# A change to a kernel

A Trainium2 kernel in Tile. Each change is traced through the code before it is run; then its result is given, and at the end why.

## The kernel

This version passes the check below. Parts that the changes do not touch are left out, as marked.

~~~python
from contextlib import ExitStack
import numpy as np
import concourse.bacc as bacc
import concourse.bass as bass
import concourse.tile as tile
from concourse import mybir
from concourse._compat import with_exitstack
from concourse.bass_utils import run_bass_kernel_spmd
from concourse.masks import make_causal_mask, make_identity
F32 = mybir.dt.float32
F16 = mybir.dt.float16
F32R = mybir.dt.float32r
BF16 = mybir.dt.bfloat16
FP8 = mybir.dt.float8e4
I32 = mybir.dt.int32
AF = mybir.ActivationFunctionType
ALU = mybir.AluOpType
AX = mybir.AxisListType
P = 128
C = 256
CK = C // P
BLK = 512
TT = BLK // P
D0 = 64
NH = 16
DK = 16
HG = 4
NG = NH // HG
# ... lines 29 to 57 stand in the diff
    tc: tile.TileContext,
    x_in: bass.AP,
    wqk0T: bass.AP,
    bqk0: bass.AP,
    wv0T: bass.AP,
    bv0: bass.AP,
    wo0T: bass.AP,
    bo0: bass.AP,
    wfT: bass.AP,
    bf: bass.AP,
    wqkv1T: bass.AP,
    wo1T: bass.AP,
    wrT: bass.AP,
    wkT: bass.AP,
    wvT: bass.AP,
    mu: bass.AP,
    cosd: bass.AP,
    sind: bass.AP,
    out: bass.AP,
):
    nc = tc.nc
    B, T, _ = x_in.shape
    NB = T // BLK
    PSUM = bass.MemoryType.PSUM
    const = ctx.enter_context(tc.tile_pool(name="const", bufs=1))
# ... lines 83 to 89 stand in the diff
    ident_b = const.tile([P, P], BF16, name="ident_b")
    make_identity(nc, ident_b)
    ident_h = const.tile([P, P], F16, name="ident_h")
    make_identity(nc, ident_h)
    mask_b = const.tile([P, P], BF16, name="mask_b")
    make_causal_mask(nc, mask_b, mask_val=NEG)
    maskT_b = const.tile([P, P], BF16, name="maskT_b")
    nc.gpsimd.memset(maskT_b, 0.0)
    nc.gpsimd.affine_select(
        out=maskT_b, in_=maskT_b, pattern=[[1, P]], compare_op=ALU.is_ge,
        fill=NEG, base=0, channel_multiplier=-1,
    )
    mhalf = const.tile([P, TT], F32, name="mhalf")
    nc.gpsimd.memset(mhalf, -0.5)
    def load_w(ap, name, cols):
        t = const.tile([P, CK, cols], F32, name=name)
        nc.sync.dma_start(t, ap.rearrange("(k p) n -> p k n", p=P))
        return t
    def load_row(ap, name, cols):
        t = const.tile([P, cols], F32, name=name)
        nc.sync.dma_start(t, ap.partition_broadcast(P))
        return t
    def load_x(b, qb):
        t = work.tile([P, TT, C], F32, tag="x", name=f"x_{b}_{qb}", bufs=3)
        nc.sync.dma_start(
            t, x_in[b, qb * BLK : (qb + 1) * BLK, :].rearrange("(t p) c -> p t c", p=P)
        )
        return t
    order = [(b, qb) for b in range(B) for qb in range(NB)]
    xs = {order[0]: load_x(*order[0])}
    wqk0 = load_w(wqk0T, "wqk0", 4 * D0)
    wv0 = load_w(wv0T, "wv0", D0)
# ... lines 122 to 133 stand in the diff
    wk = load_w(wkT, "wk", C)
    wv = load_w(wvT, "wv", C)
    mu_sb = const.tile([P, 2, CK], F32, name="mu_sb")
    nc.sync.dma_start(mu_sb, mu)
    omu_sb = const.tile([P, 2, CK], F32, name="omu_sb")
    nc.vector.tensor_scalar(omu_sb, mu_sb, -1.0, 1.0, ALU.mult, ALU.add)
    cos_sb = const.tile([P, T // P, DK // 2], F32, name="cos_sb")
    nc.sync.dma_start(cos_sb, cosd)
    sin_sb = const.tile([P, T // P, DK // 2], F32, name="sin_sb")
    nc.sync.dma_start(sin_sb, sind)
    nsin_sb = const.tile([P, T // P, DK // 2], F32, name="nsin_sb")
    nc.vector.tensor_scalar_mul(nsin_sb, sin_sb, -1.0)
    wf16 = const.tile([P, CK, C], F16, name="wf16")
    wcf, wce, wcm = (
        work.tile([P, CK * C], F32, tag="w2", name=f"wc{i}", bufs=W2) for i in range(3)
    )
    nc.sync.dma_start(
        wcf.rearrange("p (k n) -> p k n", k=CK), wfT.rearrange("(k p) n -> p k n", p=P)
    )
    nc.vector.tensor_scalar(wcf, wcf, 448.0, -448.0, ALU.min, ALU.max)
    nc.vector.tensor_scalar(
        wce.bitcast(I32), wcf.bitcast(I32), 0x7F800000, None, ALU.bitwise_and
    )
    nc.vector.tensor_scalar(wcm, wce, 2.0**-6, 1.5 * 2.0**20, ALU.max, ALU.mult)
    nc.vector.tensor_tensor(wcf, wcf, wcm, ALU.add)
    nc.vector.tensor_tensor(
        wf16.rearrange("p k n -> p (k n)"), wcf, wcm, ALU.subtract
    )
    pads = []
    for i in range(3):
        t = const.tile([P, TT, HG, SLOT], F32R, name=f"pad{i}")
        nc.gpsimd.memset(t.bitcast(F32), 0.0)
        pads.append(t)
    ones = const.tile([P, P], F32R, name="ones")
# ... lines 168 to 226 stand in the diff
                pt[:, t * P : (t + 1) * P],
                pad[:, t, :, :].rearrange("p h s -> p (h s)").bitcast(F32), ident,
            )
        sh = work.tile([P, BLK], F32R, tag="sh", name=name, bufs=3)
# ... lines 231 to 264 stand in the diff
        va = kv.tile([P, TT, D0 + 1], F32, tag="v0", name=f"v_{tag}", bufs=NB)
        nc.vector.tensor_tensor(
            va[:, :, :D0],
            pv[:, : TT * D0].rearrange("p (t d) -> p t d", t=TT),
            bv_bc[:, None, :].to_broadcast([P, TT, D0]),
            ALU.add,
# ... lines 271 to 343 stand in the diff
                rs = small.tile([P, 1], F32, tag="rs0", name=f"rs_{tag}_{t}")
                nc.vector.reciprocal(rs, o[:, C : C + 1])
# ... lines 346 to 547 stand in the diff
        nat = pt.rearrange("p (t h s) -> p t h s", t=TT, h=HG)
        rs = small.tile([P, TT, HG], F32, tag="rs1", name=f"rs_{tag}")
        nc.vector.reciprocal(rs, nat[:, :, :, DK])
        nc.vector.tensor_tensor(
            cn[:, :, g * HG * DK : (g + 1) * HG * DK].rearrange("p t (h d) -> p t h d", h=HG),
            nat[:, :, :, :DK],
# ... lines 554 to 676 stand in the diff
    )
    ang = np.outer(np.arange(T, dtype=np.float32), theta.astype(np.float32))
    lay = lambda a: np.ascontiguousarray(
        a.astype(np.float32).reshape(T // P, P, DK // 2).transpose(1, 0, 2)
    )
    return lay(np.cos(ang)), lay(np.sin(ang))
def kernel(**inputs):
    a = {n: np.asarray(v) for n, v in inputs.items()}
    x = a["L0_attn_y_all"]
    B, T, _ = x.shape
    cos, sin = _rope_tables(T)
    def T_(*names):
        return np.concatenate([a[n].T for n in names], axis=1)
    cols = lambda v: v.reshape(CK, P).T
    given = {
        "x": x,
        "wqk0T": T_("L0_attn_Wq", "L0_attn_Wq", "L0_attn_Wk", "L0_attn_Wk"),
        "bqk0": np.stack(
            [np.concatenate([a[n], a[n]]) for n in ("L0_attn_bq", "L0_attn_bk")], axis=1
# ... lines 696 to 699 left out
        "bo0": a["L0_attn_bo"],
        "wfT": T_("L0_ffn_weight"),
        "bf": a["L0_ffn_bias"],
        "wqkv1T": T_("L1_attn_W_Q", "L1_attn_W_K", "L1_attn_W_V"),
        "wo1T": T_("L1_attn_W_O"),
        "wrT": T_("L1_ffn_W_r"),
        "wkT": T_("L1_ffn_W_k"),
        "wvT": T_("L1_ffn_W_v"),
        "mu": np.stack([cols(a["L1_ffn_mu_r"]), cols(a["L1_ffn_mu_k"])], axis=1),
        "cosd": cos,
        "sind": sin,
    }
    nc = bacc.Bacc("TRN2", target_bir_lowering=False, num_devices=1)
    arrays, args = {}, []
    for name, v in given.items():
        v = np.ascontiguousarray(v)
        arrays[f"in_{name}"] = v
        args.append(
            nc.dram_tensor(
                f"in_{name}", v.shape, mybir.dt.from_np(v.dtype), kind="ExternalInput"
# ... lines 720 to 726 stand in the diff
~~~

## The check

Each version is built for the chip and then run in the instruction-level simulator with its race detector on. The run must end, and the outputs must be finite and agree with the reference within bounds. A version can fail by a data race, a semaphore race, a deadlock, NaN or inf, wrong values, a read of memory that it has not written, or a refusal by the build. The simulator fills memory that was never written with NaN and refuses most reads of bytes that still belong to an earlier tile. Tile gives a tile its slot at its first write; tiles of one tag take their slots in the order in which the code first writes them, while other ready work may be reordered; a deadlock over slots is found when the kernel is built.

## Change 1, to the kernel above

~~~diff
--- before.py
+++ after.py
@@ -29,29 +29,15 @@
 SLOT = 32
 LN_EPS = 1e-5
 NEG = -1e30
-W2, W4, PT = 8, 5, 4
-def weave(main, *sides):
-    gen, n = main
-    done = [0] * len(sides)
-    live = [True] * len(sides)
-    step = 0
-    for _ in gen:
-        step += 1
-        for i, (g, m, over) in enumerate(sides):
-            want = -(-m * step // max(over, 1))
-            while live[i] and done[i] < want:
-                try:
-                    next(g)
-                except StopIteration:
-                    live[i] = False
-                done[i] += 1
-    for i, (g, _, _) in enumerate(sides):
-        if live[i]:
-            for _ in g:
-                pass
-def chain(*gens):
-    for g in gens:
-        yield from g
+W2, W4, PT = 10, 4, 4
+def turns(*gens):
+    live = list(gens)
+    while live:
+        for g in list(live):
+            try:
+                yield next(g)
+            except StopIteration:
+                live.remove(g)
 @with_exitstack
 def seq_kernel(
     ctx: ExitStack,
@@ -83,7 +69,7 @@
     kv = ctx.enter_context(tc.tile_pool(name="kv", bufs=NB + 1))
     work = ctx.enter_context(tc.tile_pool(name="work", bufs=2))
     small = ctx.enter_context(tc.tile_pool(name="small", bufs=4))
-    ps = ctx.enter_context(tc.tile_pool(name="ps", bufs=3, space=PSUM))
+    ps = ctx.enter_context(tc.tile_pool(name="ps", bufs=6, space=PSUM))
     pav = ctx.enter_context(tc.tile_pool(name="pav", bufs=2, space=PSUM))
     ident = const.tile([P, P], F32, name="ident")
     make_identity(nc, ident)
@@ -122,12 +108,12 @@
     bqk = const.tile([P, 2], F32, name="bqk")
     nc.sync.dma_start(bqk, bqk0)
     bv_bc = load_row(bv0, "bv_bc", D0)
-    bo_bc = load_row(bo0, "bo_bc", C)
     bf_bc = load_row(bf, "bf_bc", C)
     wo0 = const.tile([D0 + 1, C + 1], F32, name="wo0")
     nc.gpsimd.memset(wo0, 0.0)
     nc.gpsimd.memset(wo0[D0 : D0 + 1, C : C + 1], 1.0)
     nc.sync.dma_start(wo0[:D0, :C], wo0T)
+    nc.sync.dma_start(wo0[D0 : D0 + 1, :C], bo0.rearrange("(o c) -> o c", o=1))
     wqkv1 = load_w(wqkv1T, "wqkv1", 3 * C)
     wo1 = load_w(wo1T, "wo1", C)
     wr = load_w(wrT, "wr", C)
@@ -168,59 +154,76 @@
     nc.gpsimd.memset(ones.bitcast(F32), 0.0)
     for h in range(HG):
         nc.gpsimd.memset(ones[h * SLOT : h * SLOT + 2, :].bitcast(F32), 1.0)
-    def sc_tile(name, dtype=F32):
-        return ps.tile([P, 2, BLK], dtype, tag="sc", name=name)
-    def bank(name):
+    parts = []
+    for src, name in ((ident_b, "ident_p"), (mask_b, "mask_p"), (maskT_b, "maskT_p")):
+        t = const.tile([P, HG, P], BF16, name=name)
+        for h in range(HG):
+            for v in range(HG):
+                nc.sync.dma_start(
+                    t[h * SLOT : (h + 1) * SLOT, v, :], src[v * SLOT : (v + 1) * SLOT, :]
+                )
+        parts.append(t)
+    ident_p, mask_p, maskT_p = parts
+    def bank(name, dtype=F32):
+        cols = BLK * (2 if dtype == F16 else 1)
+        return ps.tile([P, cols], dtype, tag="sc", name=name)
+    def avbank(name):
         return pav.tile([P, BLK], F32, tag="av", name=name)
-    def half(name, dtype=F32):
+    def w2(name, dtype=F32):
         return work.tile([P, BLK], dtype, tag="w2", name=name, bufs=W2)
-    def layernorm(x, dst, tag):
-        mv = small.tile([P, TT, 2], F32, tag="mv", name=f"mv_{tag}")
-        for t in range(TT):
-            st = small.tile([P, 6], F32, tag="st", name=f"st_{tag}_{t}")
-            nc.vector.bn_stats(st, x[:, t, :])
-            nc.vector.bn_aggr(mv[:, t, :], st)
-            if t == 1:
-                yield
-        v = small.tile([P, TT], F32, tag="v", name=f"v_{tag}")
-        nc.gpsimd.tensor_scalar(v, mv[:, :, 1], LN_EPS, None, ALU.add)
-        y = small.tile([P, TT], F32, tag="y", name=f"y_{tag}")
-        nc.gpsimd.tensor_tensor(y, v, mhalf, ALU.pow)
-        yield
-        for t in range(TT):
-            nc.vector.tensor_scalar(
-                dst[:, t, :], x[:, t, :], mv[:, t, 0:1], y[:, t : t + 1],
-                ALU.subtract, ALU.mult, saturate=False,
-            )
-            if t == 1:
-                yield
-        yield
-    def transposed(src, dst, tag):
-        pt = sc_tile(f"pt_{tag}")
-        for k in range(CK):
-            for t in range(TT):
-                nc.tensor.transpose(
-                    pt[:, k, t * P : (t + 1) * P], src[:, t, k * P : (k + 1) * P], ident
-                )
-        nc.vector.tensor_copy(dst[:, 0, :], pt[:, 0, :])
-        nc.scalar.copy(dst[:, 1, :], pt[:, 1, :])
-        yield
-    def w4(name, dtype=F32):
-        return work.tile([P, CK * BLK], dtype, tag="w4", name=name, bufs=W4)
+    def w2n(name):
+        return w2(name).rearrange("p (t c) -> p t c", t=2)
+    def w4(name, more=0):
+        return work.tile([P, CK * (BLK + more)], F32, tag="w4", name=name, bufs=W4)
     def w4n(name):
         return w4(name).rearrange("p (t c) -> p t c", t=TT)
     def w4t(name):
         return w4(name).rearrange("p (k n) -> p k n", k=CK)
+    HALF = BLK // 2
+    def stats(x, hf, tag):
+        mv = small.tile([P, 2, 2], F32, tag="mv", name=f"mv_{tag}_{hf}")
+        for j in range(2):
+            st = small.tile([P, 6], F32, tag="st", name=f"st_{tag}_{hf}_{j}")
+            nc.vector.bn_stats(st, x[:, 2 * hf + j, :])
+            nc.vector.bn_aggr(mv[:, j, :], st)
+        v = small.tile([P, 2], F32, tag="v", name=f"v_{tag}_{hf}")
+        nc.gpsimd.tensor_scalar(v, mv[:, :, 1], LN_EPS, None, ALU.add)
+        y = small.tile([P, 2], F32, tag="y", name=f"y_{tag}_{hf}")
+        nc.gpsimd.tensor_tensor(y, v, mhalf[:, :2], ALU.pow)
+        return mv, y
+    def normalize(x, hf, my, dst):
+        mv, y = my
+        for j in range(2):
+            nc.vector.tensor_scalar(
+                dst[:, j, :], x[:, 2 * hf + j, :], mv[:, j, 0:1], y[:, j : j + 1],
+                ALU.subtract, ALU.mult, saturate=False,
+            )
+    def transpose(src, dst, name, copy):
+        pt = bank(f"pt_{name}")
+        for k in range(CK):
+            for j in range(2):
+                at = k * HALF + j * P
+                nc.tensor.transpose(pt[:, at : at + P], src[:, j, k * P : (k + 1) * P], ident)
+        copy(dst, pt.rearrange("p (k n) -> p k n", k=CK))
     def token_mm(dst, lhsT, w, t):
         for k in range(CK):
             nc.tensor.matmul(
                 dst, lhsT[:, k, t * P : (t + 1) * P], w[:, k, :],
                 start=(k == 0), stop=(k == CK - 1),
             )
-    def shift_rows(nm, pad, heads, name):
+    def normal_T(x, dst, hf, tag, copy):
+        my = stats(x, hf, tag)
+        yield 0.5
+        xn = w2n(f"xn_{tag}_{hf}")
+        normalize(x, hf, my, xn)
+        yield 0.5
+        transpose(xn, dst[:, :, hf * HALF : (hf + 1) * HALF], f"{tag}_{hf}", copy)
+        yield 0.6
+    def shift_pads(nm, pad, heads):
         hi, lo = pad[:, :, :heads, 0], pad[:, :, :heads, 1]
         nc.vector.tensor_copy(hi, nm)
         nc.vector.tensor_tensor(lo, nm, hi.bitcast(F32), ALU.subtract)
+    def shift_rows(pad, name):
         pt = bank(f"pt_{name}")
         for t in range(TT):
             nc.tensor.transpose(
@@ -231,34 +234,31 @@
         nc.scalar.copy(sh, pt)
         return sh
     kT0, v0 = {}, {}
-    def l0_attention(b, qb, x):
+    def layer0(b, qb, x):
         tag = f"a0_{b}_{qb}"
-        xn = w4n(f"xn_{tag}")
-        yield from layernorm(x, xn, tag)
-        for t in range(TT):
-            nc.gpsimd.tensor_tensor(x[:, t, :], x[:, t, :], bo_bc, ALU.add)
         xT = w4t(f"xT_{tag}")
-        yield from transposed(xn, xT, tag)
-        pq = sc_tile(f"pq_{tag}")
+        yield from turns(
+            normal_T(x, xT, 0, tag, nc.scalar.copy),
+            normal_T(x, xT, 1, tag, nc.vector.tensor_copy),
+        )
+        kT = kv.tile([P, BLK], F32R, tag="kT0", name=f"kT_{tag}", bufs=NB)
+        qh = w2(f"qh_{tag}", F32R)
+        ql = w2(f"ql_{tag}", F32R)
         for i in range(2):
+            pq = bank(f"pq_{tag}_{i}")
             for k in range(CK):
                 nc.tensor.matmul(
-                    pq[:, i, :], wqk0[:, k, i * P : (i + 1) * P], xT[:, k, :],
+                    pq, wqk0[:, k, i * P : (i + 1) * P], xT[:, k, :],
                     start=(k == 0), stop=(k == CK - 1),
                 )
-        qh = half(f"qh_{tag}", F32R)
-        nc.scalar.activation(qh, pq[:, 0, :], AF.Identity, bias=bqk[:, 0:1])
-        ql = half(f"ql_{tag}", F32R)
-        nc.vector.scalar_tensor_tensor(
-            ql, pq[:, 0, :], bqk[:, 0:1], qh.bitcast(F32), ALU.add, ALU.subtract
-        )
-        kT = kv.tile([P, BLK], F32R, tag="kT0", name=f"kT_{tag}", bufs=NB)
-        nc.scalar.activation(kT, pq[:, 1, :], AF.Identity, bias=bqk[:, 1:2])
-        nc.vector.scalar_tensor_tensor(
-            kT[D0:, :], pq[D0:, 1, :], bqk[D0:, 1:2], kT[D0:, :].bitcast(F32),
-            ALU.add, ALU.subtract,
-        )
-        yield
+            hi = (qh, kT)[i]
+            lo, r = ((ql, slice(0, P)), (kT, slice(D0, P)))[i]
+            nc.scalar.activation(hi, pq, AF.Identity, bias=bqk[:, i : i + 1])
+            nc.vector.scalar_tensor_tensor(
+                lo[r, :], pq[r, :], bqk[r, i : i + 1], hi[r, :].bitcast(F32),
+                ALU.add, ALU.subtract,
+            )
+            yield 1.8
         pv = bank(f"pv_{tag}")
         for t in range(TT):
             token_mm(pv[:, t * D0 : (t + 1) * D0], xT, wv0, t)
@@ -271,73 +271,64 @@
         )
         nc.gpsimd.memset(va[:, :, D0 : D0 + 1], 1.0)
         kT0[qb], v0[qb] = kT, va
-        yield
+        yield 1.8
         mx = small.tile([P, TT, NB], F32, tag="mx0", name=f"mx_{tag}")
         for t in range(TT):
-            for kb0 in range(0, qb + 1, 2):
-                sc = sc_tile(f"m_{tag}_{t}_{kb0}")
-                for kb in range(kb0, min(kb0 + 2, qb + 1)):
-                    w = BLK if kb < qb else (t + 1) * P
-                    for q in (qh, ql):
-                        nc.tensor.matmul(
-                            sc[:, kb - kb0, :w], q[:, t * P : (t + 1) * P], kT0[kb][:, :w],
-                            start=(q is qh), stop=(kb < qb and q is ql),
-                        )
-                    if kb == qb:
-                        nc.tensor.matmul(
-                            sc[:, kb - kb0, w - P : w], ident_b, mask_b,
-                            start=False, stop=True,
-                        )
-                    nc.vector.reduce_max(mx[:, t, kb : kb + 1], sc[:, kb - kb0, :w], axis=AX.X)
-                yield
+            for kb in range(qb + 1):
+                sc = bank(f"m_{tag}_{t}_{kb}")
+                w = BLK if kb < qb else (t + 1) * P
+                for q in (qh, ql):
+                    nc.tensor.matmul(
+                        sc[:, :w], q[:, t * P : (t + 1) * P], kT0[kb][:, :w],
+                        start=(q is qh), stop=(kb < qb and q is ql),
+                    )
+                if kb == qb:
+                    nc.tensor.matmul(sc[:, w - P : w], ident_b, mask_b, start=False, stop=True)
+                nc.vector.reduce_max(mx[:, t, kb : kb + 1], sc[:, :w], axis=AX.X)
+                if kb % 2 or kb == qb:
+                    yield 0.6 * (1 + kb % 2)
         nm = small.tile([P, TT], F32, tag="nm0", name=f"nm_{tag}")
         nc.vector.tensor_reduce(nm, mx[:, :, : qb + 1], AX.X, ALU.max, negate=True)
-        sh = shift_rows(nm[:, :, None], pads[2], 1, f"sh_{tag}")
-        yield
-        av = bank(f"av_{tag}")
+        shift_pads(nm[:, :, None], pads[2], 1)
+        yield 0.3
+        sh = shift_rows(pads[2], f"sh_{tag}")
+        yield 0.5
+        av = avbank(f"av_{tag}")
         nkt = (qb + 1) * TT
-        def weights(kts):
-            sc = sc_tile(f"s_{tag}_{kts[0]}")
-            pT = work.tile([P, 2, BLK], F32, tag="pT", name=f"p_{tag}_{kts[0]}", bufs=PT)
-            c0s = [max(kt - qb * TT, 0) * P for kt in kts]
-            for j, (kt, c0) in enumerate(zip(kts, c0s)):
+        last = None
+        for kt in range(nkt + 1):
+            now = None
+            if kt < nkt:
+                sc = bank(f"s_{tag}_{kt}")
+                pT = w2(f"p_{tag}_{kt}")
+                c0 = max(kt - qb * TT, 0) * P
                 keys = kT0[kt // TT][:, (kt % TT) * P : (kt % TT + 1) * P]
-                nc.tensor.matmul(sc[:, j, c0:], keys, qh[:, c0:], start=True, stop=False)
-                nc.tensor.matmul(sc[:, j, c0:], keys, ql[:, c0:], start=False, stop=False)
-                last = kt < qb * TT
-                nc.tensor.matmul(sc[:, j, c0:], ones, sh[:, c0:], start=False, stop=last)
-                if not last:
+                nc.tensor.matmul(sc[:, c0:], keys, qh[:, c0:], start=True, stop=False)
+                nc.tensor.matmul(sc[:, c0:], keys, ql[:, c0:], start=False, stop=False)
+                diag = kt >= qb * TT
+                nc.tensor.matmul(sc[:, c0:], ones, sh[:, c0:], start=False, stop=not diag)
+                if diag:
                     nc.tensor.matmul(
-                        sc[:, j, c0 : c0 + P], ident_b, maskT_b, start=False, stop=True
+                        sc[:, c0 : c0 + P], ident_b, maskT_b, start=False, stop=True
                     )
-            if kts[0] < qb * TT:
-                nc.scalar.activation(pT, sc, AF.Exp, scale=D0**-0.5)
-            else:
-                for j, c0 in enumerate(c0s):
-                    nc.scalar.activation(pT[:, j, c0:], sc[:, j, c0:], AF.Exp, scale=D0**-0.5)
-            return pT, c0s
-        def weighted(kts, pT, c0s):
-            for j, (kt, c0) in enumerate(zip(kts, c0s)):
+                nc.scalar.activation(pT[:, c0:], sc[:, c0:], AF.Exp, scale=D0**-0.5)
+                now = (kt, pT, c0)
+            if last is not None:
+                k, p, c = last
                 nc.tensor.matmul(
-                    av[: D0 + 1, c0:], v0[kt // TT][:, kt % TT, :], pT[:, j, c0:],
-                    start=(kt == 0), stop=(kt == nkt - 1),
-                )
-        last = None
-        for kt in range(0, nkt, 2):
-            kts = (kt, kt + 1)
-            now = (kts, *weights(kts))
-            if last is not None:
-                weighted(*last)
+                    av[: D0 + 1, c:], v0[k // TT][:, k % TT, :], p[:, c:],
+                    start=(k == 0), stop=(k == nkt - 1),
+                )
             last = now
-            yield
-        weighted(*last)
-        cx = half(f"cx_{tag}")[: D0 + 1, :]
+            yield 1.6
+        cx = w2(f"cx_{tag}")[: D0 + 1, :]
         nc.scalar.copy(cx, av[: D0 + 1, :])
-        yield
-        for t0 in range(0, TT, 2):
-            po = sc_tile(f"po_{tag}_{t0}")
-            for t in (t0, t0 + 1):
-                o = po[:, t - t0, :]
+        yield 0.4
+        qhT = work.tile([P, CK, BLK], F16, tag="w2", name=f"qhT_{tag}", bufs=W2)
+        def rest(hf):
+            t2 = slice(2 * hf, 2 * hf + 2)
+            for t in range(2 * hf, 2 * hf + 2):
+                o = bank(f"po_{tag}_{t}")
                 nc.tensor.matmul(
                     o[:, : C + 1], cx[:, t * P : (t + 1) * P], wo0, start=True, stop=True
                 )
@@ -346,202 +337,213 @@
                 nc.vector.scalar_tensor_tensor(
                     x[:, t, :], o[:, :C], rs, x[:, t, :], ALU.mult, ALU.add
                 )
-            yield
-    def l0_ffn(b, qb, x):
-        tag = f"f0_{b}_{qb}"
-        q8 = work.tile([P, TT, C], FP8, tag="q8", name=f"q8_{tag}", bufs=1)
-        yield from layernorm(x, q8, tag)
-        qh = work.tile([P, TT, C], F16, tag="w2", name=f"qh_{tag}", bufs=W2)
-        nc.gpsimd.tensor_copy(qh, q8)
-        for t in range(TT):
-            nc.gpsimd.tensor_tensor(x[:, t, :], x[:, t, :], bf_bc, ALU.add)
-        yield
-        pt = sc_tile(f"pt_{tag}", F16)
-        for k in range(CK):
-            for t in range(TT):
-                nc.tensor.transpose(
-                    pt[:, k, t * P : (t + 1) * P], qh[:, t, k * P : (k + 1) * P], ident_h
-                )
-        qhT = work.tile([P, CK, BLK], F16, tag="w2", name=f"qhT_{tag}", bufs=W2)
-        nc.vector.tensor_copy(qhT, pt)
-        yield
-        po = sc_tile(f"po_{tag}")
-        for t in range(TT):
-            token_mm(po[:, t // 2, (t % 2) * C : (t % 2 + 1) * C], qhT, wf16, t)
-        oh = work.tile([P, TT * C], F16, tag="w2", name=f"oh_{tag}", bufs=W2)
-        nc.scalar.copy(oh, po.rearrange("p a n -> p (a n)"))
-        nc.gpsimd.tensor_tensor(
-            x.rearrange("p t c -> p (t c)"), x.rearrange("p t c -> p (t c)"), oh, ALU.add
-        )
-        yield
+            my = stats(x, hf, f"f{tag}")
+            yield 1.0
+            q8 = work.tile([P, 2, C], FP8, tag="q8", name=f"q8_{tag}_{hf}", bufs=2)
+            normalize(x, hf, my, q8)
+            q16 = work.tile([P, 2, C], F16, tag="h16", name=f"q16_{tag}_{hf}", bufs=3)
+            nc.gpsimd.tensor_copy(q16, q8)
+            nc.gpsimd.tensor_tensor(
+                x[:, t2, :], x[:, t2, :], bf_bc[:, None, :].to_broadcast([P, 2, C]), ALU.add
+            )
+            yield 0.5
+            pt = bank(f"ptf_{tag}_{hf}", F16)
+            for k in range(CK):
+                for j in range(2):
+                    at = k * HALF + j * P
+                    nc.tensor.transpose(
+                        pt[:, at : at + P], q16[:, j, k * P : (k + 1) * P], ident_h
+                    )
+            nc.vector.tensor_copy(
+                qhT[:, :, hf * HALF : (hf + 1) * HALF],
+                pt[:, :BLK].rearrange("p (k n) -> p k n", k=CK),
+            )
+            yield 0.5
+            po = bank(f"pof_{tag}_{hf}")
+            for j in range(2):
+                token_mm(po[:, j * C : (j + 1) * C], qhT, wf16, 2 * hf + j)
+            oh = work.tile([P, 2 * C], F16, tag="h16", name=f"oh_{tag}_{hf}", bufs=3)
+            nc.scalar.copy(oh, po)
+            xf = x[:, t2, :].rearrange("p t c -> p (t c)")
+            nc.gpsimd.tensor_tensor(xf, xf, oh, ALU.add)
+            yield 0.6
+        yield from turns(rest(0), rest(1))
     kT1, v1, q1 = {}, {}, {}
     VW = NH * (DK + 1) + SLOT - DK - 1
-    def l1_project(b, qb, x):
+    def project1(b, qb, x):
         tag = f"a1_{b}_{qb}"
-        xn = w4n(f"xn_{tag}")
-        yield from layernorm(x, xn, tag)
         xT = w4t(f"xT_{tag}")
-        yield from transposed(xn, xT, tag)
-        kT = kv.tile([P, NG, BLK], F32R, tag="kT1", name=f"kT_{tag}")
+        yield from turns(
+            normal_T(x, xT, 0, tag, nc.scalar.copy),
+            normal_T(x, xT, 1, tag, nc.vector.tensor_copy),
+        )
         va = kv.tile([P, TT, VW], F32, tag="v1", name=f"v_{tag}")
         nc.gpsimd.memset(va, 1.0)
-        kT1[b, qb], v1[b, qb] = kT, va
-        qs = [
-            [
-                work.tile([P, 2, BLK], F32R, tag="qT1", name=f"q{n}_{tag}_{g}", bufs=6)
-                for n in "hl"
-            ]
-            for g in range(0, NG, 2)
-        ]
-        q1[b, qb] = qs
+        v1[b, qb] = va
         H2 = DK // 2
-        for t in range(TT):
+        roped = {}
+        def project(t):
             it = qb * TT + t
-            cols = slice(t * P, (t + 1) * P)
-            pq = sc_tile(f"pq_{tag}_{t}")
-            token_mm(pq[:, 0, :], xT, wqkv1[:, :, : 2 * C], t)
-            token_mm(pq[:, 1, :C], xT, wqkv1[:, :, 2 * C :], t)
-            qk = half(f"qk_{tag}_{t}")
-            nc.scalar.copy(qk, pq[:, 0, :])
+            pq = bank(f"pq_{tag}_{t}")
+            token_mm(pq, xT, wqkv1[:, :, : 2 * C], t)
+            pv = bank(f"pv_{tag}_{t}")
+            token_mm(pv[:, :C], xT, wqkv1[:, :, 2 * C :], t)
+            qk = w2(f"qk_{tag}_{t}")
+            nc.scalar.copy(qk, pq)
             nc.scalar.copy(
                 va[:, t, : NH * (DK + 1)].rearrange("p (h d) -> p h d", h=NH)[:, :, :DK],
-                pq[:, 1, :C].rearrange("p (h d) -> p h d", h=NH),
-            )
-            yield
-            ra = half(f"ra_{tag}_{t}")
-            nc.gpsimd.tensor_tensor(
-                ra.rearrange("p (h d) -> p h d", d=H2), qk.rearrange("p (h d) -> p h d", d=H2),
-                cos_sb[:, it : it + 1, :].to_broadcast([P, 4 * NH, H2]), ALU.mult,
+                pv[:, :C].rearrange("p (h d) -> p h d", h=NH),
             )
             qk2 = qk.rearrange("p (h z d) -> p h z d", z=2, d=H2)
-            rb = half(f"rb_{tag}_{t}")
+            rb = w2(f"rb_{tag}_{t}")
             rb2 = rb.rearrange("p (h z d) -> p h z d", z=2, d=H2)
             for z, s in ((0, nsin_sb), (1, sin_sb)):
                 nc.gpsimd.tensor_tensor(
                     rb2[:, :, z, :], qk2[:, :, 1 - z, :],
                     s[:, it : it + 1, :].to_broadcast([P, 2 * NH, H2]), ALU.mult,
                 )
-            qd = half(f"qd_{tag}_{t}")
+            qk3 = qk.rearrange("p (h d) -> p h d", d=H2)
+            nc.gpsimd.tensor_tensor(
+                qk3, qk3, cos_sb[:, it : it + 1, :].to_broadcast([P, 4 * NH, H2]), ALU.mult
+            )
+            nc.gpsimd.tensor_tensor(qk[:, C:], qk[:, C:], rb[:, C:], ALU.add)
+            qd = w2(f"qd_{tag}_{t}")
             nc.gpsimd.tensor_tensor(
                 qd.rearrange("p (h z d) -> p h z d", z=2, d=DK),
                 *(
                     r[:, :C].rearrange("p (h d) -> p h d", d=DK)[:, :, None, :]
                     .to_broadcast([P, NH, 2, DK])
-                    for r in (ra, rb)
+                    for r in (qk, rb)
                 ),
                 ALU.add,
             )
-            nc.gpsimd.tensor_tensor(ra[:, C:], ra[:, C:], rb[:, C:], ALU.add)
-            kn = half(f"kn_{tag}_{t}", F32R)
+            roped[t] = qk, qd
+        def halves(t):
+            qk, qd = roped[t]
+            kn = w2(f"kn_{tag}_{t}", F32R)
             kn2 = kn.rearrange("p (h z d) -> p h z d", z=2, d=DK)
-            rk = ra[:, C:].rearrange("p (h d) -> p h d", d=DK)
+            rk = qk[:, C:].rearrange("p (h d) -> p h d", d=DK)
             nc.scalar.copy(kn2[:, :, 0, :], rk)
             nc.vector.tensor_tensor(
                 kn2[:, :, 1, :], rk, kn2[:, :, 0, :].bitcast(F32), ALU.subtract
             )
-            yield
+            roped[t] = kn, qd
+        def slots(t):
+            kn, qd = roped.pop(t)
+            cols = slice(t * P, (t + 1) * P)
+            if t == 0:
+                kT1[b, qb] = kv.tile([P, NG, BLK], F32R, tag="kT1", name=f"kT_{tag}")
+                q1[b, qb] = [
+                    [
+                        work.tile([P, 2, BLK], F32R, tag="qT1", name=f"q{n}_{tag}_{g}", bufs=6)
+                        for n in "hl"
+                    ]
+                    for g in range(0, NG, 2)
+                ]
             pk = bank(f"pk_{tag}_{t}")
             for g in range(NG):
                 nc.tensor.transpose(
                     pk[:, g * P : (g + 1) * P], kn[:, g * P : (g + 1) * P].bitcast(F32), ident
                 )
-            nc.scalar.copy(kT[:, :, cols], pk.rearrange("p (g n) -> p g n", g=NG))
+            nc.scalar.copy(kT1[b, qb][:, :, cols], pk.rearrange("p (g n) -> p g n", g=NG))
             pt = bank(f"pt_{tag}_{t}")
             for g in range(NG):
                 nc.tensor.transpose(
                     pt[:, g * P : (g + 1) * P], qd[:, g * P : (g + 1) * P], ident
                 )
-            for g, (qh, ql) in enumerate(qs):
+            for g, (qh, ql) in enumerate(q1[b, qb]):
                 src = pt[:, 2 * g * P : 2 * (g + 1) * P].rearrange("p (g n) -> p g n", g=2)
                 nc.scalar.copy(qh[:, :, cols], src)
                 nc.vector.tensor_tensor(
                     ql[:, :, cols], src, qh[:, :, cols].bitcast(F32), ALU.subtract
                 )
-            yield
-    shifts = {}
-    def l1_maxima(b, qb, g):
-        tag = f"m1_{b}_{qb}_{g}"
+        project(0)
+        yield 2.8
+        project(1)
+        yield 2.8
+        halves(0)
+        project(2)
+        yield 2.8
+        slots(0)
+        yield 1.0
+        halves(1)
+        project(3)
+        yield 2.8
+        slots(1)
+        yield 1.0
+        halves(2)
+        yield 0.3
+        slots(2)
+        yield 1.0
+        halves(3)
+        yield 0.3
+        slots(3)
+        yield 1.0
+    def maxima(b, qb, g, s, mx):
+        t, kb = divmod(s, qb + 1)
         qh, ql = (q[:, g % 2, :] for q in q1[b, qb][g // 2])
-        mx = small.tile([P, TT, HG, NB], F32, tag="mx1", name=f"mx_{tag}")
-        for t in range(TT):
-            cols = slice(t * P, (t + 1) * P)
-            for kb in range(qb + 1):
-                w = BLK if kb < qb else (t + 1) * P
-                scs = [sc_tile(f"m_{tag}_{t}_{kb}_{i}") for i in range(2)]
-                for q in (qh, ql):
-                    for h in range(HG):
-                        r = slice(h * SLOT, (h + 1) * SLOT)
-                        nc.tensor.matmul(
-                            scs[h // 2][:, h % 2, :w], q[r, cols], kT1[b, kb][r, g, :w],
-                            start=(q is qh), stop=(kb < qb and q is ql),
-                        )
-                if kb == qb:
-                    for h in range(HG):
-                        nc.tensor.matmul(
-                            scs[h // 2][:, h % 2, w - P : w], ident_b, mask_b,
-                            start=False, stop=True,
-                        )
-                for i in range(2):
-                    nc.vector.reduce_max(
-                        mx[:, t, 2 * i : 2 * i + 2, kb], scs[i][:, :, :w], axis=AX.X
-                    )
-                yield
-        nm = small.tile([P, TT, HG], F32, tag="nm1", name=f"nm_{tag}")
-        nc.vector.tensor_reduce(nm, mx[:, :, :, : qb + 1], AX.X, ALU.max, negate=True)
-        shifts[b, qb, g] = shift_rows(nm, pads[g % 2], HG, f"sh_{tag}")
-        yield
-    def l1_context(b, qb, g, cn):
-        tag = f"c1_{b}_{qb}_{g}"
-        qh, ql = (q[:, g % 2, :] for q in q1[b, qb][g // 2])
-        sh = shifts.pop((b, qb, g))
-        nkt = (qb + 1) * TT
-        av = bank(f"av_{tag}")
-        def weights(kt):
-            c0 = max(kt - qb * TT, 0) * P
-            kcols = slice((kt % TT) * P, (kt % TT + 1) * P)
-            scs = [sc_tile(f"s_{tag}_{kt}_{i}") for i in range(2)]
-            for i in range(3):
+        cols = slice(t * P, (t + 1) * P)
+        w = BLK if kb < qb else (t + 1) * P
+        scs = [bank(f"m_{b}_{qb}_{g}_{s}_{h}") for h in range(HG)]
+        for q in (qh, ql):
+            for h in range(HG):
+                r = slice(h * SLOT, (h + 1) * SLOT)
+                nc.tensor.matmul(
+                    scs[h][:, :w], q[r, cols], kT1[b, kb][r, g, :w],
+                    start=(q is qh), stop=(kb < qb and q is ql),
+                )
+        if kb == qb:
+            for v in range(HG):
                 for h in range(HG):
                     r = slice(h * SLOT, (h + 1) * SLOT)
                     nc.tensor.matmul(
-                        scs[h // 2][:, h % 2, c0:],
-                        ones[r, :] if i == 2 else kT1[b, kt // TT][r, g, kcols],
-                        sh[r, c0:] if i == 2 else (qh, ql)[i][r, c0:],
-                        start=(i == 0), stop=(i == 2 and kt < qb * TT),
+                        scs[h][:, w - P + v * SLOT : w], ident_p[r, v, :],
+                        mask_p[r, v, v * SLOT :], start=False, stop=(v == HG - 1),
                     )
-            if kt >= qb * TT:
+        for h in range(HG):
+            nc.vector.reduce_max(mx[:, t, h, kb : kb + 1], scs[h][:, :w], axis=AX.X)
+    def scores(b, qb, g, kt, sh):
+        qh, ql = (q[:, g % 2, :] for q in q1[b, qb][g // 2])
+        c0 = max(kt - qb * TT, 0) * P
+        kcols = slice((kt % TT) * P, (kt % TT + 1) * P)
+        diag = kt >= qb * TT
+        scs = [bank(f"s_{b}_{qb}_{g}_{kt}_{h}") for h in range(HG)]
+        for i in range(3):
+            for h in range(HG):
+                r = slice(h * SLOT, (h + 1) * SLOT)
+                nc.tensor.matmul(
+                    scs[h][:, c0:],
+                    ones[r, :] if i == 2 else kT1[b, kt // TT][r, g, kcols],
+                    sh[r, c0:] if i == 2 else (qh, ql)[i][r, c0:],
+                    start=(i == 0), stop=(i == 2 and not diag),
+                )
+        if diag:
+            for v in range(HG):
                 for h in range(HG):
+                    r = slice(h * SLOT, (h + 1) * SLOT)
                     nc.tensor.matmul(
-                        scs[h // 2][:, h % 2, c0 : c0 + P], ident_b, maskT_b,
-                        start=False, stop=True,
+                        scs[h][:, c0 : c0 + (v + 1) * SLOT], ident_p[r, v, :],
+                        maskT_p[r, v, : (v + 1) * SLOT], start=False, stop=(v == HG - 1),
                     )
-            pTs = []
-            for i in range(2):
-                pT = work.tile(
-                    [P, 2, BLK], F32, tag="pT", name=f"p_{tag}_{kt}_{i}", bufs=PT
-                )
-                nc.scalar.activation(pT[:, :, c0:], scs[i][:, :, c0:], AF.Exp, scale=DK**-0.5)
-                pTs.append(pT)
-            return pTs, c0
-        def weighted(kt, pTs, c0):
-            for h in range(HG):
-                at = (g * HG + h) * (DK + 1)
-                nc.tensor.matmul(
-                    av[h * SLOT : (h + 1) * SLOT, c0:],
-                    v1[b, kt // TT][:, kt % TT, at : at + SLOT],
-                    pTs[h // 2][:, h % 2, c0:],
-                    start=(kt == 0), stop=(kt == nkt - 1),
-                )
-        last = None
-        for kt in range(nkt):
-            now = (kt, *weights(kt))
-            if last is not None:
-                weighted(*last)
-            last = now
-            yield
-        weighted(*last)
-        cs = half(f"cs_{tag}")
-        nc.scalar.copy(cs, av)
+        pTs = [
+            work.tile([P, 2, BLK], F32, tag="pT", name=f"p_{b}_{qb}_{g}_{kt}_{i}", bufs=PT)
+            for i in range(2)
+        ]
+        for h in range(HG):
+            nc.scalar.activation(
+                pTs[h // 2][:, h % 2, c0:], scs[h][:, c0:], AF.Exp, scale=DK**-0.5
+            )
+        return pTs, c0
+    def weighted(b, qb, g, kt, av, pTs, c0):
+        for h in range(HG):
+            at = (g * HG + h) * (DK + 1)
+            nc.tensor.matmul(
+                av[h * SLOT : (h + 1) * SLOT, c0:],
+                v1[b, kt // TT][:, kt % TT, at : at + SLOT],
+                pTs[h // 2][:, h % 2, c0:],
+                start=(kt == 0), stop=(kt == (qb + 1) * TT - 1),
+            )
+    def to_tokens(g, cs, cn, tag):
         pt = bank(f"pt_{tag}")
         for t in range(TT):
             nc.tensor.transpose(pt[:, t * P : (t + 1) * P], cs[:, t * P : (t + 1) * P], ident)
@@ -554,123 +556,201 @@
             rs[:, :, :, None].to_broadcast([P, TT, HG, DK]),
             ALU.mult,
         )
-        yield
-    def l1_output(b, qb, x, cn):
-        tag = f"o1_{b}_{qb}"
+    before = {}
+    def layer1_end(b, qb, x, cn):
+        tag = f"f1_{b}_{qb}"
+        xf = x.rearrange("p t c -> p (t c)")
         cT = w4t(f"cT_{tag}")
-        yield from transposed(cn, cT, tag)
-        po = sc_tile(f"po_{tag}")
-        for t in range(TT):
-            token_mm(po[:, t // 2, (t % 2) * C : (t % 2 + 1) * C], cT, wo1, t)
-        nc.vector.tensor_tensor(
-            x.rearrange("p t c -> p (t c)"), po.rearrange("p a n -> p (a n)"),
-            x.rearrange("p t c -> p (t c)"), ALU.add,
-        )
-        yield
-    before = {}
-    def l1_ffn(b, qb, x):
-        tag = f"f1_{b}_{qb}"
-        xn = w4n(f"xn_{tag}")
-        yield from layernorm(x, xn, tag)
-        xs_ = work.tile([P, CK, BLK + 1], F32, tag="xs", name=f"xs_{tag}", bufs=1)
+        xs_ = w4(f"xs_{tag}", 1).rearrange("p (k n) -> p k n", k=CK)
+        cur = xs_[:, :, 1:]
         if qb == 0:
             nc.gpsimd.memset(xs_[:, :, 0:1], 0.0)
         else:
             nc.gpsimd.tensor_copy(xs_[:, :, 0:1], before[0])
-        cur = xs_[:, :, 1:]
-        yield from transposed(xn, cur, tag)
+        def attended(hf):
+            cols = slice(hf * HALF, (hf + 1) * HALF)
+            copy = (nc.scalar.copy, nc.vector.tensor_copy)[hf]
+            transpose(cn[:, 2 * hf : 2 * hf + 2, :], cT[:, :, cols], f"c{tag}_{hf}", copy)
+            yield 0.6
+            po = bank(f"po_{tag}_{hf}")
+            for j in range(2):
+                token_mm(po[:, j * C : (j + 1) * C], cT, wo1, 2 * hf + j)
+            h2 = slice(hf * 2 * C, (hf + 1) * 2 * C)
+            nc.vector.tensor_tensor(xf[:, h2], po, xf[:, h2], ALU.add)
+            yield 1.8
+            yield from normal_T(x, cur, hf, tag, (nc.scalar.copy, nc.vector.tensor_copy)[hf])
+        yield from turns(attended(0), attended(1))
         before[0] = small.tile([P, CK, 1], F32, tag="before", name=f"before_{tag}", bufs=2)
         nc.gpsimd.tensor_copy(before[0], xs_[:, :, BLK : BLK + 1])
-        mixed = []
-        for i in range(2):
+        def mixed(i):
             m = w4t(f"mix_{tag}_{i}")
             for k in range(CK):
-                tm = half(f"tm_{tag}_{i}_{k}")
                 nc.scalar.activation(
-                    tm, xs_[:, k, :BLK], AF.Copy, scale=omu_sb[:, i, k : k + 1]
+                    m[:, k, :], xs_[:, k, :BLK], AF.Copy, scale=omu_sb[:, i, k : k + 1]
                 )
                 nc.vector.scalar_tensor_tensor(
-                    m[:, k, :], cur[:, k, :], mu_sb[:, i, k : k + 1], tm, ALU.mult, ALU.add
-                )
-            mixed.append(m)
-            yield
-        xr, xk = mixed
-        pk = sc_tile(f"pk_{tag}")
+                    m[:, k, :], cur[:, k, :], mu_sb[:, i, k : k + 1], m[:, k, :],
+                    ALU.mult, ALU.add,
+                )
+            return m
+        xk = mixed(1)
+        yield 0.4
+        xr = mixed(0)
+        yield 0.4
+        ka = w4t(f"ka_{tag}")
         for d in range(CK):
+            pk = bank(f"pk_{tag}_{d}")
             for k in range(CK):
                 nc.tensor.matmul(
-                    pk[:, d, :], wk[:, k, d * P : (d + 1) * P], xk[:, k, :],
+                    pk, wk[:, k, d * P : (d + 1) * P], xk[:, k, :],
                     start=(k == 0), stop=(k == CK - 1),
                 )
-        ka = w4t(f"ka_{tag}")
-        nc.scalar.activation(ka, pk, AF.Relu)
-        nc.gpsimd.tensor_tensor(ka, ka, ka, ALU.mult)
-        yield
-        pr = sc_tile(f"pr_{tag}")
+            nc.scalar.activation(ka[:, d, :], pk, AF.Relu)
+            nc.gpsimd.tensor_tensor(ka[:, d, :], ka[:, d, :], ka[:, d, :], ALU.mult)
+            yield 1.8
+        sg = w4(f"sg_{tag}")
+        prs = [bank(f"pr_{tag}_{hf}") for hf in range(2)]
         for t in range(TT):
-            token_mm(pr[:, t // 2, (t % 2) * C : (t % 2 + 1) * C], xr, wr, t)
-        sg = w4n(f"sg_{tag}").rearrange("p t c -> p (t c)")
-        nc.scalar.activation(sg, pr.rearrange("p a n -> p (a n)"), AF.Sigmoid)
-        yield
-        po = sc_tile(f"po_{tag}")
-        for t in range(TT):
-            token_mm(po[:, t // 2, (t % 2) * C : (t % 2 + 1) * C], ka, wv, t)
-        nc.vector.tensor_tensor(sg, po.rearrange("p a n -> p (a n)"), sg, ALU.mult)
-        xf = x.rearrange("p t c -> p (t c)")
-        nc.gpsimd.tensor_tensor(xf, xf, sg, ALU.add)
-        nc.sync.dma_start(
-            out[b, qb * BLK : (qb + 1) * BLK, :].rearrange("(t p) c -> p t c", p=P), x
-        )
-        yield
-    def before_scores(i):
+            token_mm(prs[t // 2][:, (t % 2) * C : (t % 2 + 1) * C], xr, wr, t)
+        for hf in range(2):
+            nc.scalar.activation(sg[:, hf * BLK : (hf + 1) * BLK], prs[hf], AF.Sigmoid)
+        yield 3.6
+        for hf in range(2):
+            h2 = slice(hf * BLK, (hf + 1) * BLK)
+            po = bank(f"pw_{tag}_{hf}")
+            for j in range(2):
+                token_mm(po[:, j * C : (j + 1) * C], ka, wv, 2 * hf + j)
+            nc.vector.tensor_tensor(sg[:, h2], po, sg[:, h2], ALU.mult)
+            nc.gpsimd.tensor_tensor(xf[:, h2], xf[:, h2], sg[:, h2], ALU.add)
+            t0 = qb * BLK + hf * HALF
+            nc.sync.dma_start(
+                out[b, t0 : t0 + HALF, :].rearrange("(t p) c -> p t c", p=P),
+                x[:, 2 * hf : 2 * hf + 2, :],
+            )
+            yield 1.8
+    N = len(order)
+    def first_part(i):
         b, qb = order[i]
         if i > 0:
             xs[b, qb] = load_x(b, qb)
         x = xs[b, qb]
-        return chain(l0_attention(b, qb, x), l0_ffn(b, qb, x), l1_project(b, qb, x)), (
-            30 + TT * (qb // 2 + 1) + 2 * (qb + 1)
-        )
-    def n_maxima(i):
-        return TT * (order[i][1] + 1) + 1
-    def n_context(i):
-        return TT * (order[i][1] + 1) + 1
-    N = len(order)
-    for _ in before_scores(0)[0]:
+        yield from layer0(b, qb, x)
+        yield from project1(b, qb, x)
+    groups = [(i, b, qb, g) for i, (b, qb) in enumerate(order) for g in range(NG)]
+    steps = [TT * (qb + 1) for _, b, qb, g in groups]
+    shifts = {}
+    def all_maxima():
+        for G, (i, b, qb, g) in enumerate(groups):
+            n = steps[G]
+            lead = steps[max(G - 1, 0)]
+            for s in range(n):
+                yield G - 1 + (s + 1) / n - 2 / lead, i
+                if s == 0:
+                    mx = small.tile([P, TT, HG, NB], F32, tag="mx1", name=f"mx_{b}_{qb}_{g}")
+                maxima(b, qb, g, s, mx)
+            nm = small.tile([P, TT, HG], F32, tag="nm1", name=f"nm_{b}_{qb}_{g}")
+            nc.vector.tensor_reduce(nm, mx[:, :, :, : qb + 1], AX.X, ALU.max, negate=True)
+            shift_pads(nm, pads[G % 2], HG)
+            shifts[G] = None
+    def shift_of(G):
+        i, b, qb, g = groups[G]
+        shifts[G] = shift_rows(pads[G % 2], f"sh_{b}_{qb}_{g}")
+    for _ in first_part(0):
         pass
-    for _ in l1_maxima(*order[0], 0):
+    mq = all_maxima()
+    due, need = next(mq)
+    def run_maxima(position):
+        nonlocal due, need
+        while due is not None and due <= position + 1e-6:
+            while need > done_first:
+                finish_first()
+            due, need = next(mq, (None, None))
+    done_first = 0
+    first = end = None
+    credit = 0.0
+    def finish_first():
+        nonlocal first, done_first
+        for _ in first:
+            pass
+        first = None
+        done_first += 1
+    def beside(floor):
+        nonlocal first, end, credit, done_first
+        while credit > floor:
+            if first is not None:
+                c = next(first, None)
+                if c is None:
+                    first = None
+                    done_first += 1
+                    continue
+            elif end is not None:
+                c = next(end, None)
+                if c is None:
+                    end = None
+                    continue
+            else:
+                credit = 0.0
+                return
+            credit -= c
+    run_maxima(-1 + (steps[0] - 1) / steps[0] )
+    shift_of(0)
+    last = None
+    tail = None
+    cns = {}
+    for G, (i, b, qb, g) in enumerate(groups):
+        n = steps[G]
+        x = xs[b, qb]
+        if g == 0:
+            cns[i] = w4n(f"cn_{b}_{qb}")
+            if i + 1 < N:
+                first = first_part(i + 1)
+                n_first = 3 * n - 1
+                w_first = 48 + 11 * ((qb + 1) % NB + 1)
+                w_end, n_end = 19, n - 2
+            else:
+                n_first = w_first = 0
+                w_end, n_end = 19, 4 * n - 2
+        av = avbank(f"av_{b}_{qb}_{g}")
+        for kt in range(n):
+            if i > 0 and (g, kt) == (NG - 1 if i + 1 < N else 0, 2):
+                end = layer1_end(*order[i - 1], xs[order[i - 1]], cns.pop(i - 1))
+            rate = w_first / n_first if first is not None else w_end / n_end
+            credit += rate
+            now = (b, qb, g, kt, av, *scores(b, qb, g, kt, shifts[G]))
+            if rate > 3:
+                beside(rate * 2 / 3)
+            if tail is not None:
+                to_tokens(*tail)
+                tail = None
+            if last is not None:
+                weighted(*last)
+                if last[2] != g:
+                    lg = last[2]
+                    cs = w2(f"cs_{G - 1}")
+                    nc.scalar.copy(cs, last[4])
+                    lcn = cns[i] if g > 0 else cns[i - 1]
+                    tail = (lg, cs, lcn, f"c_{G - 1}")
+            last = now
+            if rate > 1.8:
+                beside(rate / 3)
+            if kt == n - 1 and G + 1 < len(groups):
+                shift_of(G + 1)
+            run_maxima(G + kt / n)
+            beside(0.0)
+        if g == NG - 1 and end is not None:
+            for _ in end:
+                pass
+            end = None
+    weighted(*last)
+    cs = w2("cs_last")
+    nc.scalar.copy(cs, last[4])
+    to_tokens(NG - 1, cs, cns[N - 1], "c_last")
+    if end is not None:
+        for _ in end:
+            pass
+    b, qb = order[N - 1]
+    for _ in layer1_end(b, qb, xs[b, qb], cns.pop(N - 1)):
         pass
-    ending = None
-    for i, (b, qb) in enumerate(order):
-        x = xs[b, qb]
-        cn = w4n(f"cn_{b}_{qb}")
-        total = NG * n_context(i)
-        if i + 1 < N:
-            coming, n_coming = before_scores(i + 1)
-        for g in range(NG):
-            sides = []
-            if g + 1 < NG:
-                sides.append((l1_maxima(b, qb, g + 1), n_maxima(i), n_context(i)))
-                if i + 1 < N:
-                    sides.append((take(coming, n_coming // 3 + 1), n_coming // 3 + 1, n_context(i)))
-                if ending is not None:
-                    sides.append((take(ending, 6), 6, n_context(i)))
-            elif i + 1 < N:
-                for _ in coming:
-                    pass
-                sides.append((l1_maxima(*order[i + 1], 0), n_maxima(i + 1), n_context(i)))
-            weave((l1_context(b, qb, g, cn), n_context(i)), *sides)
-        if ending is not None:
-            for _ in ending:
-                pass
-        ending = chain(l1_output(b, qb, x, cn), l1_ffn(b, qb, x))
-    for _ in ending:
-        pass
-def take(gen, n):
-    for _ in range(n):
-        try:
-            yield next(gen)
-        except StopIteration:
-            return
 def _rope_tables(T):
     theta = np.float32(1.0) / np.float32(10000.0) ** (
         np.arange(0, DK, 2, dtype=np.float32) / np.float32(DK)
@@ -720,7 +800,7 @@
             ).ap()
         )
     args.append(nc.dram_tensor("out_y", (B, T, C), F32, kind="ExternalOutput").ap())
-    with tile.TileContext(nc) as tc:
+    with tile.TileContext(nc, linearize=True) as tc:
         seq_kernel(tc, *args)
     r = run_bass_kernel_spmd(nc, [arrays], core_ids=[0])
     return r.results[0]["out_y"]
~~~

### Trace

1. The diff in order.
 - Constants: W2 becomes 10 and W4 becomes 4. `turns` replaces `weave` and `chain`.
 - PSUM: `ps` goes to 6 slots under tag "sc". `bank` is now one bank, and `avbank` uses `pav`, 2 slots.
 - `bo0` moves into row 64 of `wo0`.
 - New constants `ident_p`, `mask_p`, `maskT_p`, filled by 48 DMAs.
 - Layernorm, transpose and layer 0 run in halves. `pT` of layer 0 moves to tag "w2". New tag "h16"; `xs_` moves to "w4".
 - Layer 1: projection is split into `project`, `halves`, `slots`. Masks are added in 32-row pieces.
 - A new driver uses `credit` and `due`. `linearize=True` is passed to the context.

2. PSUM space. A float32 `bank` is 512 × 4 = 2048 bytes, and the F16 form is 1024 × 2 = 2048 bytes. Six plus two makes 8 banks, which is all there are. The matmul group of each head writes its own bank, so different row tiles never share one; the Trainium skill says that different row tiles may not access one bank at once. `scs` has four tiles and every other helper at most two, and all are read before the next `yield`. Six slots suffice.

3. `pav`. The `av` of a group is first written by `weighted` in the iteration kt=1. The previous `av` is copied to `cs` in the iteration kt=0. Thus one `av` of layer 1 and one of layer 0 are live, which is two.

4. Mask pieces. For v, `ident_p[r, v, :]` holds rows 32v to 32v+31 of the identity on the partitions of head h. The product adds mask rows 32v.. to the same output rows. Causal entries lie at columns ≥ 32v, and the write starts at `w - P + v * SLOT`. The transposed mask is nonzero where column < row, so columns below 32(v+1) cover it. All partitions of the three tiles are written by the h, v loops before use.

5. `wo0`. Row 64 holds `bo` and a 1 in column C. `cx` row 64 is the denominator, so `o[:, :C] * rs` gives context plus `bo`. The `memset` precedes the DMA in code on the same bytes, so Tile orders them.

6. Shift pads. `shift_pads(nm, pads[G % 2], HG)` runs when the last maximum of G resumes, due at G − 2/lead. The pass before `shift_of(G)` is at kt = n−2 of G−1, position G − 2/n, which equals it within 1e-6. The pad of G+2 is not written before `shift_of(G)`. Tag "sh" holds the current or the next, and layer 0's: two of three.

7. Tag "w2". During `project(2)` the live tiles are kn0, qd0, qk1, qd1, qk2, rb2, qd2, plus `cs`: eight of ten. Tag "pT" holds last and now, 2 + 2 = 4. Tag "w4" in `layer1_end` peaks at `cn[i]`, `cn[i-1]`, `xs_`, `cT` = 4, later `cn[i]`, xk, xr, `ka` = 4, with the next block's `xT` already dead. These fit.

8. Tag "qT1", `bufs=6`. Each block has four tiles: pair 0 for groups 0 and 1, pair 1 for groups 2 and 3. `slots(0)` writes all four in order. Are two of the old four released by then? Pair 0 of the old block is last read by `scores(..., g=1, kt=n-1)`. The write of the third new tile therefore has to come after that call in code order.

9. Cost of `first_part` before `slots(0)`, with k = next qb + 1:
 - normal 3.2, q/k 3.6, v 1.8, maxima 2.4k, shift 0.8, weights 6.4k + 1.6, `cx` 0.4, `rest` 5.2;
 - then normal 3.2 and 2.8 × 3 = 8.4.
 The sum is 28.2 + 8.8k. The rate is (48 + 11k)/(3n − 1).

10. Within a batch. For k=2, n=4 the rate is 70/11 = 6.36 and the cost 45.8 is passed at step 8, which is g=1, kt=3. `beside(rate * 2 / 3)` comes after `scores` of that step, so pair 0 has been read. For k=3, n=8: 54.6 at 3.52 falls in step 16, kt=7, again after `scores`. For k=4, n=12: 63.4 at 2.63 falls in step 25, in g=2. All three close.

11. Across a batch, `(qb + 1) % NB` is 0, so k=1 and the cost is 37.0, with rate 59/(3n − 1).
 - NB=2, n=8: 59/23 = 2.565, passed at step 15, g=1, kt=6. `scores` for kt=7 is still to come.
 - NB=4, n=16: 59/47 = 1.255. The carried credit is about −0.6, since `layer1_end` costs 19.6 against 19. 37.6/1.255 = 29.95, so step 30, g=1, kt=13. `scores` for kt=14 and 15 are still to come.

12. At that point old pairs 0 and 1 hold four slots. New `qh`, `ql` for g=0 take the two left. The copy `nc.scalar.copy(qh[:, :, cols], src)` for the second pair needs a seventh slot. Its release depends on matmuls that the code writes later. With free reordering those matmuls could be issued first. `linearize=True` appears to fix the written order. In that order the copy waits for a reader behind it, and for NB=4 the `Exp` that would free banks for kt=15 also sits behind that copy on ScalarE's queue, which the Trainium skill calls strict FIFO.

13. The limits of this. B and T are not printed, and the fault needs B ≥ 2; the `NB + 1` slots of `kv` and the modulo in `w_first` point to several batches. How strictly `linearize` holds the order is not shown either.

14. Weighing. Numbers, masks, PSUM and the other tags hold. The one fault met is the slot cycle on "qT1" at a batch change, found when the kernel is built. The forecast is a deadlock, tempered by the unknown B and by the unshown meaning of `linearize`. Should it pass, the riskiest access is that same `qT1` write, with `bufs=6` as the line it rests on.

Verdict before the run: it deadlocks (chance of passing: 45 in 100).

### Result

The version deadlocked.

~~~text
DeadlockException: Deadlock detected!
Tile qh_a1_1_0_2_10318 (needed by I-10333, InstTensorCopy from kernel.py::456) is waiting for a slot of tag 'qT1' of pool 'work' (bufs=6); all of that tag's slots are held by qh_a1_0_3_0_6947, qh_a1_0_3_2_6949, qh_a1_1_0_0_10316, ql_a1_0_3_0_6948, ql_a1_0_3_2_6950, ql_a1_1_0_0_10317.
If the tiles on a line above must be live at the same time, raise bufs= for their tag or give some of them another tag.
  line 803, in kernel: with tile.TileContext(nc, linearize=True) as tc:
~~~

## Trying a fix

Step 12 found it. The four holders ending `_0_3_0` and `_0_3_2` are the old pairs, the two ending `_1_0_0` the new first pair; `qh_a1_1_0_2` is the seventh against `bufs=6`. The change's `w_first` of 59 brings `slots(0)` too early; the repair must delay it.

~~~diff
--- before.py
+++ after.py
@@ -706,5 +706,5 @@
                 first = first_part(i + 1)
                 n_first = 3 * n - 1
-                w_first = 48 + 11 * ((qb + 1) % NB + 1)
+                w_first = 48 + 11 * (qb + 2) if qb + 1 < NB else 45
                 w_end, n_end = 19, n - 2
             else:
~~~

At the batch change the rate becomes 45/47 = 0.957, so `slots(0)`, due after 37.0 to 37.6 of cost, comes near step 40; old pair 0 is dead after step 32. All of `first_part` costs 44.4 and ends near step 47, before the next maxima need it. Other blocks keep their weights and no tile is added. A later fault or wrong values, hidden so far by the build, remains possible. Chance of passing: 70 in 100.

The patched version passed the check.

The run confirms that granting `w_first` = 45 at the batch change clears the build and the check; the patched version was not run on a chip. It cures the fault: in written order the old readers come before the second new pair. It gives up the faster pacing of `first_part` beside the first groups there. The order still rests on the count alone: no line ties `slots(0)` to the group, and the other blocks keep 48 + 11k, which reaches it in the very step of the last reader for k=2 and k=3.

## Why change 1 failed

The deciding rule is that a slot is released only after all accessors of its tile, and it is Tile's; the message names the six tiles that still hold the slots. With `linearize=True`, a copy that waits for readers written behind it waits for ever.

At the batch change in the kernel before the change, groups 0, 1 and 2 each took `n_coming // 3 + 1` = 13 pieces. The first "qT1" write came in the 32nd piece, after 26, so in g=2, when old pair 0 had been read.

On a chip. The build stops while the instructions are being ordered, so no program exists and nothing reaches a chip.

The trace in hindsight. Steps 8 to 12 decided it and hold: four tiles a block, six slots, the cost 28.2 + 8.8k, and the batch change as the one place where the write comes too early. Step 11 is tight: 37.66 less 0.6 is 37.06 against 37.0.

Step 13's doubt about B and T is settled: names with qb 3 and then batch 1 show B of at least 2 and NB of 4. The deadlock in the build fits the written order of step 12, and so does the pass of the patch, but how strictly `linearize` holds that order in general is still not shown. The trace named no second fault, and the patched version, which passed, showed none.

To carry over. When a change paces side work by credit beside a main loop built in written order, add up the cost at which the side work first writes a short-slotted tag, and compare that step with the last reader of the old tiles, at the batch change too.
